# A change to a kernel

A Trainium2 kernel in raw Bass. Each change is traced through the code before it is run; then its result is given, and at the end why.

## The inputs

From the reference program:

~~~python
kernel_name = 'mk_flamingo_gated_d1_seqx_r4_21a56a'
~~~

The reference program's inputs, by name, type and shape:

~~~text
x: float32 [2, 1024, 256]
ctx_1024: float32 [2, 77, 256]
g_xattn: float32 [1]
g_ffn: float32 [1]
L0_xattn_Wq: float32 [256, 1024]
L0_xattn_Wkv: float32 [256, 2048]
L0_xattn_Wo: float32 [1024, 256]
L0_xattn_null_kv: float32 [2, 64]
L0_xattn_q_scale: float32 [64]
L0_xattn_k_scale: float32 [64]
L0_xattn_ln_in_g: float32 [256]
L0_xattn_ln_in_b: float32 [256]
L0_xattn_ln_ctx_g: float32 [256]
L0_xattn_ln_ctx_b: float32 [256]
L0_xattn_ln_out_g: float32 [256]
L0_xattn_ln_out_b: float32 [256]
L0_ffn_Wm: float32 [3072, 256]
L0_ffn_Wp: float32 [256, 3072]
L0_ffn_Wc1: float32 [64, 256]
L0_ffn_Wc2: float32 [3072, 64]
~~~

## The kernel

This version passes the check below. Parts that the changes do not touch are left out, as marked.

~~~python
from contextlib import ExitStack
import concourse.bass as bass
from concourse import mybir
F32 = mybir.dt.float32
F32R = mybir.dt.float32r
I32 = mybir.dt.int32
ALU = mybir.AluOpType
ACT = mybir.ActivationFunctionType
AX = mybir.AxisListType
P = 128
HEADS, HD = 16, 64
SCALE = 8.0
# ... lines 13 to 19 stand in the diff
        self.eng, self.sem, self.n = eng, sem, 0
    def put(self, instruction):
        self.n += 1
        instruction.then_inc(self.sem, 1)
# ... lines 24 to 37 stand in the diff
    B, N, D = x.shape
    J = ctx_in.shape[1]
    KEYS = J + 1
    PACK = HEADS * KEYS
    KT = (PACK + P - 1) // P
    PAIRS = HEADS // 2
    INNER = HEADS * HD
    TILES = B * N // P
    TPB = TILES // B
    CT = 4
    CW = CT * P
    CH = TILES // CT
    CPB = CH // B
    DK = D // P
# ... lines 52 to 67 left out
    with es:
        def sem(name):
            return es.enter_context(nc.semaphore(name))
# ... lines 71 to 89 left out
        part_i = place("part_i", [P, 1], I32)
        flag = place("flag", [1, 1], I32)
        G = place("G", [P, D], F32)
        TB = place("TB", [P, D], F32)
# ... lines 94 to 97 left out
        rows = place("rows", [7, D], F32, o_rows)
# ... lines 99 to 107 left out
        AB = DK * PACK * 4
# ... lines 109 to 117 left out
        Wqh = place("Wqh", [P, DK, INNER], F32R)
        Wql = place("Wql", [P, DK, INNER], F32R)
        o_end = top[0]
        o_sq = top[0]
        sq_a = place("sq_a", [P, INNER], F32)
# ... lines 123 to 134 left out
        sq = (sq_a, place("sq_b", [P, INNER], F32))
        wq_raw = place("wq_raw", [P, DK, INNER], F32, o_vw)
        Wkv_s = place("Wkv_s", [P, DK, 2 * INNER], F32, o_vw + 8192)
        wqT = place("wqT", [P, PAIRS, D], F32, o_vw + 3 * 8192)
        ksq = place("ksq", [KEYS, B, INNER], F32, o_vw + 4 * 8192)
        kn = place("kn", [KEYS, B, INNER], F32, o_a)
        cT = place("cT", [P, DK, B * J], F32, o_a + 2 * AB)
        cx = place("cx", [J, B, D], F32, o_a + 2 * AB + 2048)
        cz = place("cz", [J, B, D], F32, o_a + 2 * AB + 4096)
# ... lines 144 to 174 left out
        ps = es.enter_context(nc.psum_tensor("ps", [P, 8, 512], F32))
# ... lines 176 to 181 left out
        def cuts(t):
            return [slice(0, P), slice(P, D)] if t == TILES - 1 else [slice(0, D)]
# ... lines 184 to 187 left out
        def cols(name, n):
            col[name] = slice(used[0], used[0] + n)
# ... lines 190 to 193 left out
        gates = cols("gates", 2)
        tg = cols("tg", 2)
        par = cols("par", 14)
        in_gb = par.rearrange("p (k a) -> p a k", k=DK)[:, 0:2, :]
        cx_gb = par.rearrange("p (k a) -> p a k", k=DK)[:, 2:4, :]
# ... lines 199 to 202 left out
        mv_x = cols("mv_x", 2 * (TILES - CT)).rearrange("p (k s) -> p k s", k=TILES - CT)
        vr_x = cols("vr_x", 2 * (TILES - CT)).rearrange("p (s k) -> p s k", s=2)
        rs_all = cols("rs_all", B + TILES)
        nb_all = cols("nb_all", B + TILES)
        rs_x, nb_x = rs_all[:, B:], nb_all[:, B:]
# ... lines 208 to 237 left out
        TOK = CH * CW
        gx = later("gx", [P, DK, TOK])
# ... lines 240 to 247 left out
        gidx_i = later("gidx_i", [P, FULL], I32)
        gfid = later("gfid", [P, FTF])
        gfid_i = later("gfid_i", [P, FTF], I32)
        gones = later("gones", [P, P])
        gr = later("gr", [HID, B, P])
        gmask = later("gmask", [P, 4, B, FTF])
        g_act, g_hist, g_new, g_comb = (gmask[:, a].rearrange("p b j -> p (b j)") for a in range(4))
        gdiff = later("gdiff", [P, B * FTF])
        gck = later("gck", [P, FTF])
        grank = later("grank", [P, 2, FTF])
# ... lines 258 to 267 stand in the diff
        pool_chain, dve_chain, act_chain = sem("pool_chain"), sem("dve_chain"), sem("act_chain")
# ... lines 269 to 274 stand in the diff
            sem, ("pe_q", "squared", "ss_ready", "rq_max", "rq_guess", "rq_ready"))
        pe_scores, scaled, exped, den_ready, normed = map(
            sem, ("pe_scores", "scaled", "exped", "den_ready", "normed"))
        pe_pT, p_hi, p_lo = sem("pe_pT"), sem("p_hi"), sem("p_lo")
        pe_vw, o_copied, o_added, u_ready, x1_ready = map(sem, ("pe_vw", "o_copied", "o_added", "u_ready", "x1_ready"))
        var_ready, rs_guess, rs_ready = sem("var_ready"), sem("rs_guess"), sem("rs_ready")
        out_in = sem("out_in")
        gb_in, qk_ready, kss_ready, kr_guess = map(sem, ("gb_in", "qk_ready", "kss_ready", "kr_guess"))
        filled, pe_par, z_first = sem("filled"), sem("pe_par"), sem("z_first")
        wm_hi, wm_lo, wp_hi, wp_lo = map(sem, ("wm_hi", "wm_lo", "wp_hi", "wp_lo"))
        zf_ready, pe_cT, xc_hi, xc_lo = map(sem, ("zf_ready", "pe_cT", "xc_hi", "xc_lo"))
        pe_h, h_hi, h_lo, pe_y, y_ready = map(sem, ("pe_h", "h_hi", "h_lo", "pe_y", "y_ready"))
        y_scaled, y_added = sem("y_scaled"), sem("y_added")
        cz_ready, pe_czT, cT_ready, pe_k, k_copied, k_squared, khat_ready = map(
            sem, ("cz_ready", "pe_czT", "cT_ready", "pe_k", "k_copied", "k_squared", "khat_ready"))
        pe_kT, kb_put, pe_a, a_hi, a_lo = map(sem, ("pe_kT", "kb_put", "pe_a", "a_hi", "a_lo"))
        pe_v, vb_ready, nullv_put, pe_vwp, vw_hi, vw_lo = map(
            sem, ("pe_v", "vb_ready", "nullv_put", "pe_vwp", "vw_hi", "vw_lo"))
        search_pe, search_dve, ck_copied, flag_ready, wc_cut = map(
            sem, ("search_pe", "search_dve", "ck_copied", "flag_ready", "wc_cut"))
        g_w, g_h, g_relu, g_y, g_add, g_small, g_pe, g_copy, g_iota, g_out, g_sum, g_z, g_turn = map(
            sem, ("g_w", "g_h", "g_relu", "g_y", "g_add", "g_small", "g_pe", "g_copy", "g_iota", "g_out", "g_sum",
                  "g_z", "g_turn"))
        G_PE = 1 + 2 * B + 1
        G_SMALL = 2 + B + 3
        held = sem("held")
# ... lines 301 to 307 stand in the diff
        A_BANK = (7, 5, 6, 4, 7, 5, 6, 4, 7, 5, 6, 4)
        VWJ = [(b, m) for b in range(B) for m in range(0, KT, 2)]
        VW_BANK = [(2, 3)[n % 2] for n in range(len(VWJ))]
        QP = [(0, 1), (2, 3), (2, 3)] + [(0, 1)] * (TILES - 3)
        KTB = ((6, 4), (0, 1))
# ... lines 313 to 320 left out
        def kb_block(b, g, s):
            return KB[HD * s:HD * s + HD, b, 4 * g:4 * g + 4, KEYS * s:KEYS * s + KEYS]
        def kt_block(b, g, half):
            return ps[half, KTB[b][g], 0:4 * KEYS].rearrange("p (i j) -> p i j", i=4)
        block = es.enter_context(nc.Block())
        def general_dve(dve):
# ... lines 327 to 339 left out
            for t in range(TILES):
# ... lines 341 to 343 left out
                dve.tensor_copy(gx[:, :, P * t:P * t + P], ps[:, t % 2, 0:D].rearrange("p (k n) -> p k n", k=DK)).then_inc(g_z, 1)
# ... lines 345 to 352 left out
            with dve.Fori(0, 3) as s:
                at = [2]
                def do(ins):
                    at[0] += 1
                    ins.then_inc(g_sum, 1)
                    dve.wait_ge(g_sum, s * K + at[0])
                do(dve.memset(gn[:, :, :], 0.0))
                dve.memset(gs[:, 30:31], 0.0)
                with dve.Fori(0, FTF) as j:
                    n0 = CH * (s * FTF + j)
                    for c in range(CH):
# ... lines 364 to 366 left out
                        src = ps[:, 4 + 2 * (c % 2):6 + 2 * (c % 2), :]
                        dve.tensor_tensor(dst, dst, src, ALU.add).then_inc(g_add, 1)
# ... lines 369 to 372 left out
                for b in range(B):
                    do(dve.tensor_scalar(gr[:, b, :], ps[0:HID, 7, b:b + 1].to_broadcast([HID, P]), 0.0, None,
# ... lines 375 to 402 left out
                do(dve.scalar_tensor_tensor(gx[:, :, :], gx[:, :, :], done, gn[:, :, :], ALU.mult, ALU.add))
# ... lines 404 to 411 left out
            for t in range(TILES):
# ... lines 413 to 415 left out
                dve.scalar_tensor_tensor(gout[:, t // CT % 2, t % CT, :], ps[:, t % 2, 0:D], tg[:, 1:2],
                                         resid[:, t, :], ALU.mult, ALU.add).then_inc(g_out, 1)
        @block.sync
        def _(sp):
            def x_load(g):
# ... lines 421 to 434 stand in the diff
            sp.dma_start(wqT[:, :, :], WqT.rearrange("(i p) n -> p i n", p=P)).then_inc(wqT_in, 16)
            sp.dma_start(Wo_s[:, :, :], Wo.rearrange("(i p) n -> p i n", p=P)).then_inc(wo_in, 16)
            with nc.allow_non_contiguous_dma(reason="rows of parameters"):
                sp.dma_start(G[:, :], ln_out_g.partition_broadcast(P)).then_inc(out_in, 16)
                sp.dma_start(TB[:, :], ln_out_b.partition_broadcast(P)).then_inc(out_in, 16)
                for a in range(2):
                    sp.dma_start(w_c1[:, :, HID * a:HID * a + HID],
                                 Wc1T.rearrange("(k p) h -> p k h", p=P)).then_inc(wc_in, 16)
            x_load(2)
            x_load(3)
            sp.wait_ge(pe_vwp, len(VWJ))
            sp.dma_start(wp_raw[:, :, :], wp_v[:, 0:FT, :]).then_inc(wm_in, 16)
            sp.dma_start(wm_raw[:, :, :], wm_v[:, :, 0:ITER]).then_inc(wm_in, 16)
            sp.wait_ge(pe_vw, TILES)
            for a in range(2):
                sp.dma_start(w_c2[HID * a:HID * a + HID, :], Wc2T).then_inc(wc_in, 16)
            for c in range(CH - 1):
                sp.wait_ge(y_ready, min(CT * c + CT, 9))
                if c == 2:
                    sp.wait_ge(y_added, 3)
                sp.dma_start(ot[c], yo[:, c % 2, :, :]).then_inc(y_out[c], 16)
            c = CH - 1
            for k0, k1, n, done in ((0, CT - 1, 6, y_out[c]), (CT - 1, CT, 8, y_last)):
                sp.wait_ge(y_added, n)
                sp.dma_start(ot[c][:, k0:k1, :], yo[:, c % 2, k0:k1, :]).then_inc(done, 16)
            sp.wait_ge(flag_ready, 1)
            go = sp.value_load(flag[0:1, 0:1])
            with sp.If(go > 0):
                with sp.Fori(0, 3) as s:
                    with sp.Fori(0, FTF) as j:
                        sp.wait_ge(g_y, CH * (s * FTF + j) + CH)
                        sp.dma_start(gwm[:, :, :], wm_v[:, :, bass.ds(j * P, P)]).then_inc(g_w, 16)
                        sp.dma_start(gwp[:, :], WpT[bass.ds(j * P, P), :]).then_inc(g_w, 16)
                for c in range(CH):
                    sp.wait_ge(g_out, CT * c + CT)
                    sp.dma_start(ot[c], gout[:, c % 2, :, :]).then_inc(g_out2[c], 16)
                for c in range(CH):
                    sp.wait_ge(g_out2[c], 16)
            with sp.Else():
                sp.nop()
            sp.wait_ge(y_last, 16)
            for c in range(CH):
                sp.wait_ge(y_out[c], 16)
        @block.gpsimd
        def _(pool):
# ... lines 480 to 483 left out
            with nc.allow_non_contiguous_dma(reason="the null key for every head"):
                for b in range(B):
                    pool.dma_start(kn[J:KEYS, b, :].rearrange("o (h d) -> o h d", h=HEADS),
                                   null_kv[0:1, :].unsqueeze(1).to_broadcast([1, HEADS, HD])).then_inc(nullk_in, 16)
# ... lines 488 to 491 left out
            def xn_low(c):
                pool.wait_ge(xn_full, DK * c + DK)
# ... lines 494 to 496 left out
            def normalise(t):
                pool.wait_ge(den_ready, t + 1)
                pool.tensor_tensor(
                    E[:, t % 2, 0:PACK].rearrange("p (h j) -> p h j", h=HEADS),
                    E[:, t % 2, 0:PACK].rearrange("p (h j) -> p h j", h=HEADS),
                    rden[:, t % 2, :].unsqueeze(2).to_broadcast([P, HEADS, KEYS]),
                    ALU.mult).then_inc(normed, 1)
            def add_attention(s):
# ... lines 505 to 507 left out
                do(pool.tensor_tensor(u[:, s % 2, :], u[:, s % 2, :], G[:, :], ALU.mult))
                do(pool.tensor_tensor(u[:, s % 2, :], u[:, s % 2, :], TB[:, :], ALU.add))
                pool.tensor_tensor(resid[:, s, :], resid[:, s, :], u[:, s % 2, :],
                                   ALU.add).then_inc(x1_ready, 1)
            def quarters(n):
                return [slice(n // 4 * i, n // 4 * i + n // 4) for i in range(4)]
# ... lines 514 to 524 left out
            xn_low(0)
            pool.memset(VB[:, PAIRS - 2:, :, :], 0.0).then_inc(zeroed, 1)
            xn_low(1)
            do(pool.memset(ones_b[:, :], 0.0))
            for s in range(2):
                do(pool.memset(ones_b[HD * s:HD * s + HD, HD * s:HD * s + HD], 1.0))
# ... lines 531 to 546 stand in the diff
                    wp_low(0)
                    wp_low(1)
                if t in TURN:
                    xn_low(TURN[t])
                normalise(t)
                add_attention(t - 2)
            for t in range(TILES, TILES + 2):
                add_attention(t - 2)
            pool.wait_ge(wc_in, 16 * 4)
            thirds = [slice(ITER * n, ITER * n + ITER) for n in range(3)]
# ... lines 557 to 562 left out
            for t in range(9, TILES):
                for n, cut in enumerate(cuts(t)):
# ... lines 565 to 568 left out
            go = pool.value_load(flag[0:1, 0:1])
            with pool.If(go > 0):
                pool.iota(gidx_i[:, :], pattern=[[1, FULL]], base=0, channel_multiplier=0).then_inc(g_iota, 1)
                pool.iota(gfid_i[:, :], pattern=[[P, FTF]], base=0, channel_multiplier=1).then_inc(g_iota, 1)
                pool.wait_ge(g_iota, 3)
            with pool.Else():
# ... lines 575 to 588 stand in the diff
                    act.wait_ge(pe_xT, 2)
                for t in range(CT * g + k0, CT * g + k1):
                    act.activation(z[:, t % CT, :], resid[:, t, :], ACT.Identity, scale=rs_x[:, t:t + 1],
# ... lines 592 to 611 stand in the diff
            def squared_keys(b):
                act.wait_ge(k_copied, 2 * b + 2)
                act.wait_ge(nullk_in, 16 * B)
                act.activation(ksq[:, b, :], kn[:, b, :], ACT.Square).then_inc(k_squared, 1)
            def key_norms():
                act.wait_ge(kss_ready, 1)
                chain[0] += 1
                act.activation(krt, kss, ACT.Ln).then_inc(act_chain, 1)
                act.wait_ge(act_chain, chain[0])
                act.activation(krk, krt, ACT.Exp, scale=-0.5).then_inc(kr_guess, 1)
            def values(g):
# ... lines 623 to 625 left out
                src = ps[:, VBK[g], 0:n * B * J].rearrange("p (i b j) -> p i b j", i=n, b=B)
                for s in range(2):
                    half = slice(HD * s, HD * s + HD)
                    at = P + KEYS * s
                    act.activation(VB[half, i0:i0 + n, :, at:at + J], src[half, :, :, :], ACT.Copy).then_inc(vb_ready, 1)
            def key_blocks(b):
                act.wait_ge(zeroed, 1)
                act.wait_ge(qk_ready, 1)
                for g in range(2):
                    act.wait_ge(pe_kT, PAIRS * b + 4 * g + 4)
                    for s in range(2):
                        half = slice(HD * s, HD * s + HD)
                        act.activation(kb_block(b, g, s), kt_block(b, g, half), ACT.Copy,
                                       scale=qk[half, :]).then_inc(kb_put, 1)
# ... lines 640 to 650 left out
            def xn_high(c):
                act.wait_ge(xn_full, DK * c + DK)
                act.activation(xnh[c][:, :, :], xf[:, :, :], ACT.Copy).then_inc(xn_hi, 1)
            def squares(i):
# ... lines 655 to 657 left out
                b0 = QP[i][0]
                act.activation(sq[i % 2][:, :], ps[:, b0:b0 + 2, :].rearrange("p b n -> p (b n)"),
                               ACT.Square).then_inc(squared, 1)
            def query_norms(r):
                t0, t1 = RG[r]
                act.wait_ge(rq_max, r + 1)
                act.activation(rqt[:, 0:HEADS * (t1 - t0)], ss[:, HEADS * t0:HEADS * t1], ACT.Ln).then_inc(act_chain, 1)
                chain[0] += 1
                act.wait_ge(act_chain, chain[0])
                act.activation(rq[:, HEADS * t0:HEADS * t1], rqt[:, 0:HEADS * (t1 - t0)], ACT.Exp,
                               scale=-0.5).then_inc(rq_guess, 1)
            def row_norms(t):
                (n0, n1), par = norms(t), t % 2
                act.wait_ge(var_ready, t - 1)
                act.activation(rt_n[:, par, n0:n1], var_n[:, par, n0:n1], ACT.Ln).then_inc(act_chain, 1)
                chain[0] += 1
                act.wait_ge(act_chain, chain[0])
                act.activation(rs_n[:, t, n0:n1], rt_n[:, par, n0:n1], ACT.Exp, scale=-0.5).then_inc(rs_guess, 1)
            def exps(t):
                act.wait_ge(scaled, 3 * t + 3)
                act.activation(E[:, t % 2, 0:PACK], E[:, t % 2, 0:PACK], ACT.Exp).then_inc(exped, 1)
# ... lines 679 to 683 left out
            def norm_out(s):
# ... lines 685 to 691 left out
                act.activation(u[:, par, :], ob[:, par, :], ACT.Identity, scale=rs_n[:, t, 1:2],
                               bias=nb_n[:, t, 1:2]).then_inc(u_ready, 1)
            def norm_x(c):
                act.wait_ge(nbx_ready, 2)
                act.wait_ge(pe_xT, c - 1)
                for s in range(QT * c, QT * c + QT):
                    act.activation(z[:, s % CT, :], resid[:, s, :], ACT.Identity, scale=rs_x[:, s:s + 1],
                                   bias=nb_x[:, s:s + 1]).then_inc(z_more, 1)
# ... lines 700 to 708 left out
            def ffn_in(f, k0=0, k1=CT):
# ... lines 710 to 714 left out
                for k in range(k0, k1):
                    s = CT * f + k
                    act.activation(z[:, k, :], resid[:, s, :], ACT.Identity, scale=rs_f[:, s:s + 1],
                                   bias=nb_f[:, s:s + 1]).then_inc(zf_ready, 1)
# ... lines 719 to 725 left out
                act.activation(hh[f][:, j, :], ps[:, hidden_bank(n), :], ACT.Relu,
                               accum_out=hs[:, j, f:f + 1]).then_inc(h_hi, 1)
            def wm_high(h):
                act.wait_ge(wm_in, 32)
                act.wait_ge(pe_scores, 3 * 4)
                act.activation(Wmh[:, h, :], wm_raw[:, h, :], ACT.Copy).then_inc(wm_hi, 1)
# ... lines 732 to 750 stand in the diff
            squares(1)
            key_blocks(0)
            key_blocks(1)
# ... lines 754 to 759 stand in the diff
            values_out(0)
            first_z(1, 2, 4)
            for n in range(4, 7):
                a_high(n)
            values_out(1)
            a_high(7)
            xn_high(2)
# ... lines 767 to 770 left out
            xn_high(3)
# ... lines 772 to 775 left out
            squares(4)
            for n in range(5, 7):
                values_out(n)
            squares(5)
            norm_x(4)
# ... lines 781 to 786 stand in the diff
            squares(7)
            for t in range(1, TILES):
                n = {9: 0, 10: 4, 13: 8, 14: 12}.get(t)
                probs_high(t - 1, 0)
                probs_high(t - 1, 1)
# ... lines 792 to 803 left out
                if t in TURN:
                    xn_high(TURN[t])
# ... lines 806 to 856 left out
            for n, bank in enumerate((0, 5, 3)):
# ... lines 858 to 860 left out
            act.wait_ge(tanh_done, 1)
            for t in range(9, TILES):
# ... lines 863 to 865 left out
                for cut in cuts(t):
                    act.activation(yo[:, t // CT % 2, t % CT, cut], ps[:, y_bank(t), cut], ACT.Copy,
                                   scale=tg[:, 1:2]).then_inc(y_scaled, 1)
            act.wait_ge(flag_ready, 1)
            go = act.value_load(flag[0:1, 0:1])
            with act.If(go > 0):
                with act.Fori(0, 3) as s:
                    with act.Fori(0, FTF) as j:
                        for c in range(CH):
# ... lines 875 to 877 left out
                            act.activation(ghm[:, c, :], ps[:, c, :], ACT.Relu,
                                           scale=gmask[:, 0, c // CPB, bass.ds(j, 1)]).then_inc(g_relu, 1)
# ... lines 880 to 886 left out
        def _(dve):
            chain = Chain(dve, dve_chain)
            do, put = chain.do, chain.put
            def parameters():
                dve.wait_ge(pe_par, 1)
# ... lines 892 to 909 stand in the diff
                    put(dve.bn_stats(st_x[:, B + k, :], resid[:, k, :]))
            def first_norm():
                dve.wait_ge(dve_chain, chain.n)
# ... lines 913 to 919 stand in the diff
            def later_stats(g):
                t0, t1 = XG[g]
                dve.wait_ge(x_in[g], 16)
                for t in range(t0, t1):
                    put(dve.bn_stats(st_x[:, t - CT, :], resid[:, t, :]))
            def later_norm():
                n = TILES - CT
                dve.wait_ge(dve_chain, chain.n)
# ... lines 928 to 934 stand in the diff
                dve.wait_ge(pe_xT, c + 1)
                if c:
                    dve.wait_ge(xn_hi, c)
                    dve.wait_ge(xn_lo, c)
                for k in range(DK):
                    dve.tensor_scalar(xf[:, k, :], ps[:, XB[c], QW * k:QW * k + QW], in_gb[:, 0, k:k + 1],
                                      in_gb[:, 1, k:k + 1], ALU.mult, ALU.add).then_inc(xn_full, 1)
            def sum_squares(i):
                dve.wait_ge(squared, i + 1)
                dve.tensor_reduce(ss[:, HEADS * i:HEADS * i + HEADS], sq[i % 2][:, :].rearrange("p (h d) -> p h d", d=HD),
# ... lines 945 to 950 left out
            def query_norms(r):
                t0, t1 = RG[r]
                dve.wait_ge(rq_guess, r + 1)
                v, y, tt = ss[:, HEADS * t0:HEADS * t1], rq[:, HEADS * t0:HEADS * t1], rqt[:, 0:HEADS * (t1 - t0)]
                do(dve.tensor_tensor(tt, y, y, ALU.mult))
                do(dve.scalar_tensor_tensor(tt, tt, -0.5, v, ALU.mult, ALU.mult))
                dve.scalar_tensor_tensor(y, tt, 1.5, y, ALU.add, ALU.mult).then_inc(rq_ready, 1)
            def scale_scores(t, g):
                h0, n = SG[g]
                if g == 0:
                    dve.wait_ge(rq_ready, [i for i, (a, b) in enumerate(RG) if a <= t < b][0] + 1)
# ... lines 962 to 965 left out
                dve.tensor_tensor(
                    E[:, t % 2, KEYS * h0:KEYS * (h0 + n)].rearrange("p (h j) -> p h j", h=n),
                    ps[:, BS[g], 0:KEYS * n].rearrange("p (h j) -> p h j", h=n),
                    r.unsqueeze(2).to_broadcast([P, n, KEYS]), ALU.mult).then_inc(scaled, 1)
# ... lines 970 to 988 left out
            def variances(t):
                n0, n1 = norms(t)
                par = t % 2
                dve.tensor_scalar(var_n[:, par, n0:n1], mv_n[:, par, n0:n1, 1], LN_EPS, None,
                                  ALU.add).then_inc(var_ready, 1)
            def inverse_roots(t):
                n0, n1 = norms(t)
                par = t % 2
                y, v, tt = rs_n[:, t, n0:n1], var_n[:, par, n0:n1], rt_n[:, par, n0:n1]
                dve.wait_ge(rs_guess, t - 1)
                do(dve.tensor_tensor(tt, y, y, ALU.mult))
                do(dve.scalar_tensor_tensor(tt, tt, -0.5, v, ALU.mult, ALU.mult))
                do(dve.scalar_tensor_tensor(y, tt, 1.5, y, ALU.add, ALU.mult))
# ... lines 1002 to 1017 left out
            def null_values():
                dve.wait_ge(zeroed, 1 + PAIRS // 2)
                for s in range(2):
                    half = slice(HD * s, HD * s + HD)
                    at = P + KEYS * s + J
                    dve.tensor_copy(VB[half, :, :, at:at + 1].rearrange("p i b o -> p (i b) o"),
                                    nv[half, :].unsqueeze(1).to_broadcast([HD, PAIRS * B, 1])).then_inc(nullv_put, 1)
            def key_sums(b):
                dve.wait_ge(k_squared, b + 1)
                do(dve.tensor_reduce(
                    krt[:, HEADS * b:HEADS * b + HEADS], ksq[:, b, :].rearrange("p (h d) -> p h d", d=HD),
                    AX.X, ALU.add))
                if b == B - 1:
                    dve.tensor_scalar(kss, krt, NORM_EPS * NORM_EPS, None, ALU.max).then_inc(kss_ready, 1)
            def scale_keys():
# ... lines 1033 to 1036 left out
                for b in range(B):
                    kv = kn[:, b, :].rearrange("p (h d) -> p h d", d=HD)
                    dve.tensor_tensor(kv, kv, krk[:, HEADS * b:HEADS * b + HEADS].unsqueeze(2).to_broadcast(
                        [KEYS, HEADS, HD]), ALU.mult).then_inc(khat_ready, 1)
# ... lines 1041 to 1056 left out
            def add_ffn(t):
# ... lines 1058 to 1061 left out
                dve.scalar_tensor_tensor(yo[:, f % 2, k, :], ps[:, y_bank(t), 0:D], tg[:, 1:2],
                                         resid[:, t, :], ALU.mult, ALU.add).then_inc(y_ready, 1)
            def partition_ids():
                pid, thr = srch[:, 3:4], srch[:, 4:5]
                dve.memset(onec, 1.0).then_inc(filled, 1)
                dve.wait_ge(g_iota, 1)
                do(dve.tensor_copy(pid, part_i[:, :]))
                do(dve.tensor_scalar(thr, pid, SPREAD - 0.5, -float(SPREAD), ALU.is_gt, ALU.mult))
# ... lines 1070 to 1087 stand in the diff
            later_stats(2)
            null_values()
            sum_squares(1)
            later_stats(3)
            later_norm()
# ... lines 1093 to 1208 left out
            r_wide = r.unsqueeze(2).to_broadcast([P, B, SPREAD])
# ... lines 1210 to 1237 left out
            do(dve.tensor_scalar(need[0:1], ps[0:1, BC[1], 1:2], -float(FULL), float(FULL * B), ALU.mult, ALU.add))
# ... lines 1239 to 1246 left out
        def _(pe):
# ... lines 1248 to 1251 left out
            def turn_x(c):
# ... lines 1253 to 1256 left out
                if c == 1:
                    pe.wait_ge(qk_ready, 1)
# ... lines 1259 to 1269 left out
            def queries(i, halves=(0, 1)):
                c, k0 = i // QT, P * (i % QT)
                if 0 in halves:
# ... lines 1273 to 1277 left out
                    elif i == 1:
                        pe.wait_ge(k_copied, 4)
# ... lines 1280 to 1283 left out
                    elif i == 4:
                        pe.wait_ge(xn_full, DK * 4)
                    else:
                        pe.wait_ge(squared, i)
                if 1 in halves and i in (8, 10, 12):
                    pe.wait_ge(xn_full, DK * (6 + (i - 8) // 2))
                for n in halves:
                    for k in range(DK):
                        w = slice(512 * n, 512 * n + 512)
                        mm = three(ps[:, QP[i][n], :], xnh[c][:, k, k0:k0 + P], xnl[c][:, k, k0:k0 + P],
                                   Wqh[:, k, w], Wql[:, k, w], k == 0, k == DK - 1)
                if 1 in halves:
# ... lines 1296 to 1315 stand in the diff
                    mm.then_inc(pe_k, 1)
            def values():
# ... lines 1318 to 1326 stand in the diff
                            mm = pe.matmul(ps[:, VBK[g], B * J * i:B * J * i + B * J], Wkv_s[:, k, at:at + P],
                                           cT[:, k, :], start=k == 0, stop=k == DK - 1)
                    mm.then_inc(pe_v, 1)
            def key_turns(b):
                pe.wait_ge(khat_ready, b + 1)
# ... lines 1332 to 1342 stand in the diff
                b, k, g = AJ[n]
                i0, ni = VG[g]
                if n == 0:
# ... lines 1346 to 1353 stand in the diff
                    at = PAIRW * (i - i0)
                    mm = pe.matmul(ps[:, A_BANK[n], at:at + PAIRW], wqT[:, i, P * k:P * k + P], KB[:, b, i, :],
                                   start=True, stop=True)
                mm.then_inc(pe_a, 1)
            def values_times_wo(n):
                b, m = VWJ[n]
                if n == 0:
                    pe.wait_ge(vb_ready, 2 * len(VG))
                    pe.wait_ge(nullv_put, 2)
                    pe.wait_ge(wo_in, 16)
# ... lines 1364 to 1374 left out
            def scores(t, g):
# ... lines 1376 to 1382 left out
                w = slice(KEYS * h0, KEYS * (h0 + n))
# ... lines 1384 to 1401 left out
            def turn_probs(s, g):
# ... lines 1403 to 1405 left out
                if g == 0:
                    pe.wait_ge(normed, s + 1)
                    if s == 0:
                        pe.wait_ge(zeroed, 2 + PAIRS // 2)
                        pe.wait_ge(xn_full, DK * 5)
                    for f, after in enumerate((8, 12)):
# ... lines 1412 to 1432 left out
            def hidden_tile(n):
# ... lines 1434 to 1447 left out
                for k in range(DK):
                    w = slice(P * j, P * j + P)
# ... lines 1450 to 1452 left out
            def project(t, halves=(0, 1)):
                f, k = t // CT, t % CT
                if 0 not in halves:
# ... lines 1456 to 1460 left out
                if 0 not in halves:
# ... lines 1462 to 1472 left out
                for j in range(FT // 2 * halves[0], FT // 2 * (halves[-1] + 1)):
                    if t >= 8:
                        pe.wait_ge(h_lo, FT * f + j + 1)
                    w = slice(P * k, P * k + P)
                    mm = three(ps[:, y_bank(t), 0:D], hh[f][:, j, w], hl[f][:, j, w],
                               Wph[:, j, :], Wpl[:, j, :], j == 0, j == FT - 1)
                if 1 in halves:
                    mm.then_inc(pe_y, 1)
            def keep_busy(n):
# ... lines 1482 to 1495 stand in the diff
            queries(1)
            key_turns(0)
            key_turns(1)
            queries(2)
            for n in range(3):
# ... lines 1501 to 1579 left out
            def candidates():
                pe.wait_ge(search_dve, 3)
                pe.wait_ge(wc_cut, 3)
                for j, bank in enumerate((0, 1, 5, 6, 3, 4)):
                    w = slice(512 * j, 512 * j + 512)
# ... lines 1585 to 1601 left out
            pe.wait_ge(wc_in, 16 * 4)
# ... lines 1603 to 1620 left out
            with pe.If(go > 0):
# ... lines 1622 to 1626 left out
                with pe.Fori(0, 3) as s:
                    pe.wait_ge(g_small, s * G_SMALL + 1)
                    pe.sem_inc(held, 1)
                    with pe.Fori(0, FTF) as j:
# ... lines 1631 to 1633 left out
                        for c in range(CH):
                            for k in range(DK):
                                mm = pe.matmul(ps[:, c, :], gwm[:, k, :], gx[:, k, CW * c:CW * c + CW],
# ... lines 1637 to 1666 left out
                for t in range(TILES):
                    if t >= 2:
                        pe.wait_ge(g_out, t - 1)
                    for k in range(DK):
                        mm = pe.transpose(ps[:, t % 2, P * k:P * k + P], gx[:, k, P * t:P * t + P], ident[:, :])
# ... lines 1672 to 1700 left out
~~~

## The check

Each version is built for the chip and then run in the instruction-level simulator with its race detector on. The run must end, and the outputs must be finite and agree with the reference within bounds. A version can fail by a data race, a semaphore race, a deadlock, NaN or inf, wrong values, a read of memory that it has not written, or a refusal by the build. The simulator fills memory that was never written with NaN and refuses most reads of bytes that still belong to an earlier tile.

## Change 1, to the kernel above

~~~diff
--- before.py
+++ after.py
@@ -13,7 +13,6 @@
 LN_EPS = 1e-5
 NORM_EPS = 1e-12
 R = 0.7
-RSQRT_GUESS = float(0x5F3759DF)
 SPREAD = 64
 class Chain:
     def __init__(self, eng, sem):
@@ -24,14 +23,6 @@
     def do(self, instruction):
         self.put(instruction)
         self.eng.wait_ge(self.sem, self.n)
-def rsqrt(dve, do, y, v, t):
-    yi = y.bitcast(I32)
-    do(dve.tensor_scalar(yi, v.bitcast(I32), 1, None, ALU.arith_shift_right))
-    do(dve.tensor_scalar(yi, yi, -1.0, RSQRT_GUESS, ALU.mult, ALU.add))
-    for _ in range(3):
-        do(dve.tensor_tensor(t, y, y, ALU.mult))
-        do(dve.scalar_tensor_tensor(t, t, -0.5, v, ALU.mult, ALU.mult))
-        do(dve.scalar_tensor_tensor(y, t, 1.5, y, ALU.add, ALU.mult))
 def flamingo_block(nc, x, ctx_in, g_xattn, g_ffn, Wq, Wkv, Wo, null_kv, q_scale, k_scale,
                    ln_in_g, ln_in_b, ln_ctx_g, ln_ctx_b, ln_out_g, ln_out_b,
                    WmT, WpT, Wc1T, Wc2T, WqT, out):
@@ -258,10 +249,11 @@
         gs = later("gs", [P, 32])
         gout = later("gout", [P, 2, CT, D])
         x_in = [sem(f"x_in{g}") for g in range(len(XG))]
-        gate_in, wq_in, wk_in, wv_in, wo_in, wqT_in, ctx_dma, par_in, nullk_in, wm_in, wc_in = map(
-            sem, ("gate_in", "wq_in", "wk_in", "wv_in", "wo_in", "wqT_in", "ctx_dma", "par_in", "nullk_in", "wm_in",
+        gate_in, wq_in, wv_in, wo_in, wqT_in, ctx_dma, par_in, nullk_in, wm_in, wc_in = map(
+            sem, ("gate_in", "wq_in", "wv_in", "wo_in", "wqT_in", "ctx_dma", "par_in", "nullk_in", "wm_in",
                   "wc_in"))
         y_out = [sem(f"y_out{c}") for c in range(CH)]
+        wk_in = [sem(f"wk_in{n}") for n in range(2)]
         y_last = sem("y_last")
         consts = sem("consts")
         zeroed = sem("zeroed")
@@ -269,6 +261,7 @@
         tanh_done, g_done = sem("tanh_done"), sem("g_done")
         wq_hi, wq_lo = sem("wq_hi"), sem("wq_lo")
         nbc_ready = sem("nbc_ready")
+        lv_ready, lr_guess = sem("lv_ready"), sem("lr_guess")
         nbx_ready, z_ready, z_more, pe_xT, xn_full, xn_hi, xn_lo = map(
             sem, ("nbx_ready", "z_ready", "z_more", "pe_xT", "xn_full", "xn_hi", "xn_lo"))
         pe_q, squared, ss_ready, rq_max, rq_guess, rq_ready = map(
@@ -301,7 +294,7 @@
         g_out2 = [sem(f"g_out{c}") for c in range(CH)]
         SG = [(0, 6), (6, 5), (11, 5)]
         VG = [(0, 3), (3, 3), (6, 2)]
-        VBK = (4, 7, 5)
+        VBK = (5, 6, 4)
         PG = [(k0, min(k0 + 4, KT)) for k0 in range(0, KT, 4)]
         AG = len(VG)
         AJ = [(b, k, g) for b in range(B) for k in range(DK) for g in range(AG)]
@@ -421,14 +414,15 @@
                 t0, t1 = XG[g]
                 sp.dma_start(resid[:, t0:t1, :], xt[:, t0:t1, :]).then_inc(x_in[g], 16)
             sp.dma_start(cx[:, :, :], ctx_in.rearrange("b j d -> j b d")).then_inc(ctx_dma, 16)
+            twice = [(4, q_scale.rearrange("(o n) -> o n", o=1)), (5, k_scale.rearrange("(o n) -> o n", o=1)),
+                     (6, null_kv[1:2, :])]
+            for a, src in twice:
+                sp.dma_start(rows[a:a + 1, 0:P].rearrange("o (s n) -> o s n", s=2),
+                             src.unsqueeze(1).to_broadcast([1, 2, HD])).then_inc(par_in, 16)
+            wkv_v = Wkv.rearrange("(k p) n -> p k n", p=P)
+            sp.dma_start(Wkv_s[:, :, 0:512], wkv_v[:, :, 0:512]).then_inc(wk_in[0], 16)
             x_load(0)
-            for s in range(2):
-                half = slice(HD * s, HD * s + HD)
-                sp.dma_start(rows[4:5, half], q_scale.rearrange("(o n) -> o n", o=1)).then_inc(par_in, 16)
-                sp.dma_start(rows[5:6, half], k_scale.rearrange("(o n) -> o n", o=1)).then_inc(par_in, 16)
-                sp.dma_start(rows[6:7, half], null_kv[1:2, :]).then_inc(par_in, 16)
-            wkv_v = Wkv.rearrange("(k p) n -> p k n", p=P)
-            sp.dma_start(Wkv_s[:, :, 0:INNER], wkv_v[:, :, 0:INNER]).then_inc(wk_in, 16)
+            sp.dma_start(Wkv_s[:, :, 512:INNER], wkv_v[:, :, 512:INNER]).then_inc(wk_in[1], 16)
             sp.dma_start(wq_raw[:, :, :], Wq.rearrange("(k p) n -> p k n", p=P)).then_inc(wq_in, 16)
             sp.dma_start(Wkv_s[:, :, INNER:], wkv_v[:, :, INNER:]).then_inc(wv_in, 16)
             x_load(1)
@@ -531,16 +525,19 @@
             pool.iota(part_i[:, :], pattern=[[0, 1]], base=0, channel_multiplier=1).then_inc(g_iota, 1)
             xn_low(2)
             xn_low(3)
-            pool.wait_ge(tanh_done, 1)
-            pool.wait_ge(out_in, 16 * 2)
-            gx = tg[:, 0:1]
-            pool.tensor_scalar(G[:, :], G[:, :], gx, None, ALU.mult).then_inc(g_done, 1)
-            pool.tensor_scalar(TB[:, :], TB[:, :], gx, None, ALU.mult).then_inc(g_done, 1)
-            pool.wait_ge(g_done, 2)
             pool.wait_ge(pe_vwp, len(VWJ))
             pool.memset(E[:, :, PACK:], 0.0).then_inc(zeroed, 1)
             xn_low(4)
+            def gated_parameters():
+                pool.wait_ge(tanh_done, 1)
+                pool.wait_ge(out_in, 16 * 2)
+                gx = tg[:, 0:1]
+                pool.tensor_scalar(G[:, :], G[:, :], gx, None, ALU.mult).then_inc(g_done, 1)
+                pool.tensor_scalar(TB[:, :], TB[:, :], gx, None, ALU.mult).then_inc(g_done, 1)
+                pool.wait_ge(g_done, 2)
             for t in range(TILES):
+                if t == 1:
+                    gated_parameters()
                 if t in (6, 7):
                     wm_low(t - 6)
                 if t == 10:
@@ -575,14 +572,28 @@
                 pool.nop()
         @block.scalar
         def _(act):
+            for a, src in enumerate((ln_in_g, ln_in_b, ln_ctx_g, ln_ctx_b)):
+                act.dma_start(rows[a:a + 1, :], src.rearrange("(o n) -> o n", o=1)).then_inc(gb_in, 16)
             act.dma_start(gates[:, 0:1], g_xattn.partition_broadcast(P)).then_inc(gate_in, 16)
             act.dma_start(gates[:, 1:2], g_ffn.partition_broadcast(P)).then_inc(gate_in, 16)
-            for a, src in enumerate((ln_in_g, ln_in_b, ln_ctx_g, ln_ctx_b)):
-                act.dma_start(rows[a:a + 1, :], src.rearrange("(o n) -> o n", o=1)).then_inc(gb_in, 16)
-            act.wait_ge(gate_in, 16 * 2)
-            act.activation(tg, gates, ACT.Tanh).then_inc(tanh_done, 1)
             act.preload_act_table_set("natural_log_exp_and_others")
             chain = [0]
+            def tanh_of_gates():
+                act.wait_ge(gate_in, 16 * 2)
+                act.activation(tg, gates, ACT.Tanh).then_inc(tanh_done, 1)
+                act.preload_act_table_set("natural_log_exp_and_others")
+            def root_guess(n, y, v, tt):
+                act.wait_ge(lv_ready, n + 1)
+                act.activation(tt, v, ACT.Ln).then_inc(act_chain, 1)
+                chain[0] += 1
+                act.wait_ge(act_chain, chain[0])
+                act.activation(y, tt, ACT.Exp, scale=-0.5).then_inc(lr_guess, 1)
+            def context_norm():
+                root_guess(0, rs_all[0:J, 0:B], vr_x[0:J, 0, 0:B], vr_x[0:J, 1, 0:B])
+            def first_norm():
+                root_guess(1, rs_all[:, B:B + CT], vr_x[:, 0, B:B + CT], vr_x[:, 1, B:B + CT])
+            def later_norm():
+                root_guess(2, rs_x[:, CT:], vr_x[:, 0, :], vr_x[:, 1, :])
             def first_z(g, k0=0, k1=CT):
                 act.wait_ge(nbx_ready, g + 1)
                 if g:
@@ -592,20 +603,18 @@
                                    bias=nb_x[:, t:t + 1]).then_inc(z_first, 1)
             def context():
                 act.wait_ge(nbc_ready, 1)
-                for b in range(B):
-                    act.activation(cz[:, b, :], cx[:, b, :], ACT.Identity, scale=rs_all[0:J, b:b + 1],
-                                   bias=nb_all[0:J, b:b + 1]).then_inc(cz_ready, 1)
+                act.activation(cz[:, 0, :], cx[:, 0, :], ACT.Identity, scale=rs_all[0:J, 0:1],
+                               bias=nb_all[0:J, 0:1]).then_inc(cz_ready, 1)
             def context_turned():
                 act.wait_ge(qk_ready, 1)
                 act.wait_ge(pe_czT, 1)
-                for k in range(DK):
-                    act.activation(cT[:, k, :], ps[:, 5, B * J * k:B * J * k + B * J], ACT.Identity,
-                                   scale=cx_gb[:, 0, k:k + 1], bias=cx_gb[:, 1, k:k + 1]).then_inc(cT_ready, 1)
+                act.activation(cT[:, 0, :], ps[:, 5, 0:B * J], ACT.Identity,
+                               scale=cx_gb[:, 0, 0:1], bias=cx_gb[:, 1, 0:1]).then_inc(cT_ready, 1)
             def wq_high(k):
                 act.wait_ge(wq_in, 16)
                 act.activation(Wqh[:, k, :], wq_raw[:, k, :], ACT.Copy).then_inc(wq_hi, 1)
-            def keys(b):
-                for n in range(2):
+            def keys(b, halves=(0, 1)):
+                for n in halves:
                     act.wait_ge(pe_k, 2 * b + n + 1)
                     act.activation(kn[0:J, b, 512 * n:512 * n + 512], ps[0:J, KBK[b][n], :],
                                    ACT.Copy).then_inc(k_copied, 1)
@@ -732,19 +741,23 @@
             def wp_high(h):
                 act.wait_ge(pe_q, TILES)
                 act.activation(Wph[:, 4 * h:4 * h + 4, :], wp_raw[:, 4 * h:4 * h + 4, :], ACT.Copy).then_inc(wp_hi, 1)
+            context_norm()
             context()
             context_turned()
-            first_z(0)
+            keys(0, (0,))
+            first_norm()
+            first_z(0, 0, 2)
+            keys(0, (1,))
+            first_z(0, 2, 4)
+            squared_keys(0)
             wq_high(0)
             xn_high(0)
             wq_high(1)
-            keys(0)
-            squared_keys(0)
-            xn_high(1)
             keys(1)
             squared_keys(1)
             values(0)
             key_norms()
+            xn_high(1)
             values(1)
             squares(0)
             values(2)
@@ -754,6 +767,7 @@
             squares(2)
             for n in range(3):
                 a_high(n)
+            later_norm()
             first_z(1, 0, 2)
             squares(3)
             a_high(3)
@@ -781,6 +795,7 @@
             for n in range(7, 10):
                 values_out(n)
             squares(6)
+            tanh_of_gates()
             exps(0)
             xn_high(4)
             norm_x(5)
@@ -892,18 +907,31 @@
                 do(dve.tensor_copy(par[:, 0:11], ps[:, 7, 0:11]))
                 dve.tensor_scalar(qk, sc2[:, 0:1], sc2[:, 1:2], SCALE, ALU.mult, ALU.mult).then_inc(qk_ready, 1)
             def variances_in(b0, n):
-                do(dve.tensor_scalar(vr_x[:, 0, b0:b0 + n], mv_x[:, b0:b0 + n, 1], 1.0 + LN_EPS, LN_EPS * LN_EPS,
-                                     ALU.mult, ALU.add))
+                dve.tensor_scalar(vr_x[:, 0, b0:b0 + n], mv_x[:, b0:b0 + n, 1], 1.0 + LN_EPS, LN_EPS * LN_EPS,
+                                  ALU.mult, ALU.add).then_inc(lv_ready, 1)
+            def refine(n, y, v, tt):
+                dve.wait_ge(lr_guess, n + 1)
+                do(dve.tensor_tensor(tt, y, y, ALU.mult))
+                do(dve.scalar_tensor_tensor(tt, tt, -0.5, v, ALU.mult, ALU.mult))
+                do(dve.scalar_tensor_tensor(y, tt, 1.5, y, ALU.add, ALU.mult))
             def context_norm():
                 dve.wait_ge(ctx_dma, 16)
                 for b in range(B):
                     (put if b < B - 1 else do)(dve.bn_stats(st_x[0:J, b, :], cx[:, b, :]))
                 for b in range(B):
                     (put if b < B - 1 else do)(dve.bn_aggr(mv_x[0:J, b, :], st_x[0:J, b, :]))
-                do(dve.tensor_scalar(vr_x[0:J, 0, 0:B], mv_x[0:J, 0:B, 1], LN_EPS, None, ALU.add))
-                rsqrt(dve, do, rs_all[0:J, 0:B], vr_x[0:J, 0, 0:B], vr_x[0:J, 1, 0:B])
+                dve.tensor_scalar(vr_x[0:J, 0, 0:B], mv_x[0:J, 0:B, 1], LN_EPS, None, ALU.add).then_inc(lv_ready, 1)
+                refine(0, rs_all[0:J, 0:B], vr_x[0:J, 0, 0:B], vr_x[0:J, 1, 0:B])
                 dve.scalar_tensor_tensor(nb_all[0:J, 0:B], mv_x[0:J, 0:B, 0], -1.0, rs_all[0:J, 0:B],
                                          ALU.mult, ALU.mult).then_inc(nbc_ready, 1)
+                dve.wait_ge(nbc_ready, 1)
+                dve.tensor_scalar(cz[:, 1, :], cx[:, 1, :], rs_all[0:J, 1:2], nb_all[0:J, 1:2],
+                                  ALU.mult, ALU.add).then_inc(cz_ready, 1)
+            def context_turned():
+                dve.wait_ge(pe_czT, 1)
+                dve.wait_ge(qk_ready, 1)
+                dve.tensor_scalar(cT[:, 1, :], ps[:, 6, 0:B * J], cx_gb[:, 0, 1:2], cx_gb[:, 1, 1:2],
+                                  ALU.mult, ALU.add).then_inc(cT_ready, 1)
             def first_stats(k0, k1):
                 dve.wait_ge(x_in[0], 16)
                 for k in range(k0, k1):
@@ -913,7 +941,7 @@
                 for k in range(CT):
                     (put if k < CT - 1 else do)(dve.bn_aggr(mv_x[:, B + k, :], st_x[:, B + k, :]))
                 variances_in(B, CT)
-                rsqrt(dve, do, rs_all[:, B:B + CT], vr_x[:, 0, B:B + CT], vr_x[:, 1, B:B + CT])
+                refine(1, rs_all[:, B:B + CT], vr_x[:, 0, B:B + CT], vr_x[:, 1, B:B + CT])
                 dve.scalar_tensor_tensor(nb_all[:, B:B + CT], mv_x[:, B:B + CT, 0], -1.0, rs_all[:, B:B + CT],
                                          ALU.mult, ALU.mult).then_inc(nbx_ready, 1)
                 dve.wait_ge(nbx_ready, 1)
@@ -928,7 +956,7 @@
                 for k in range(n):
                     (put if k < n - 1 else do)(dve.bn_aggr(mv_x[:, k, :], st_x[:, k, :]))
                 variances_in(0, n)
-                rsqrt(dve, do, rs_x[:, CT:], vr_x[:, 0, :], vr_x[:, 1, :])
+                refine(2, rs_x[:, CT:], vr_x[:, 0, :], vr_x[:, 1, :])
                 dve.scalar_tensor_tensor(nb_x[:, CT:], mv_x[:, :, 0], -1.0, rs_x[:, CT:],
                                          ALU.mult, ALU.mult).then_inc(nbx_ready, 1)
             def xn_whole(c):
@@ -1070,18 +1098,18 @@
                 do(dve.tensor_tensor(srch[:, 10:11], pid, thr, ALU.add))
                 do(dve.tensor_scalar(pid, srch[:, 10:11], 1.0, None, ALU.add))
             context_norm()
-            first_stats(0, 2)
             parameters()
-            first_stats(2, CT)
+            context_turned()
+            first_stats(0, CT)
             first_norm()
             xn_whole(0)
+            key_sums(0)
             for h in range(DK):
                 dve.wait_ge(wq_hi, h + 1)
                 dve.tensor_tensor(Wql[:, h, :], wq_raw[:, h, :], Wqh[:, h, :].bitcast(F32),
                                   ALU.subtract).then_inc(wq_lo, 1)
+            key_sums(1)
             xn_whole(1)
-            key_sums(0)
-            key_sums(1)
             scale_keys()
             sum_squares(0)
             later_stats(1)
@@ -1296,20 +1324,20 @@
                     mm.then_inc(pe_q, 1)
             def turn_parameters():
                 pe.wait_ge(gb_in, 16 * 4)
-                pe.wait_ge(par_in, 16 * 6)
+                pe.wait_ge(par_in, 16 * 3)
                 pe.transpose(ps[:, 7, 0:7], rows[0:7, 0:P], ident[0:7, 0:7])
                 pe.transpose(ps[:, 7, 7:11], rows[0:4, P:2 * P], ident[0:4, 0:4]).then_inc(pe_par, 1)
             def context_turn():
                 pe.wait_ge(cz_ready, B)
                 for k in range(DK):
                     for b in range(B):
-                        mm = pe.transpose(ps[:, 5, J * (B * k + b):J * (B * k + b) + J],
+                        mm = pe.transpose(ps[:, 5 + k, J * b:J * b + J],
                                           cz[:, b, P * k:P * k + P], ident[0:J, 0:J])
                 mm.then_inc(pe_czT, 1)
             def keys(b):
                 pe.wait_ge(cT_ready, DK)
-                pe.wait_ge(wk_in, 16)
                 for n in range(2):
+                    pe.wait_ge(wk_in[n], 16)
                     for k in range(DK):
                         mm = pe.matmul(ps[0:J, KBK[b][n], :], cT[:, k, J * b:J * b + J],
                                        Wkv_s[:, k, 512 * n:512 * n + 512], start=k == 0, stop=k == DK - 1)
@@ -1318,9 +1346,9 @@
                 pe.wait_ge(wv_in, 16)
                 for g, (i0, n) in enumerate(VG):
                     if g < 2:
-                        pe.wait_ge(xn_full, DK * g + DK)
+                        pe.wait_ge(k_copied, g + 1)
                     else:
-                        pe.wait_ge(k_copied, 1)
+                        pe.wait_ge(xn_full, DK)
                     for i in range(n):
                         for k in range(DK):
                             at = INNER + P * (i0 + i)
@@ -1332,11 +1360,11 @@
                 for i in range(PAIRS):
                     if i == 0:
                         if b == 0:
-                            pe.wait_ge(k_copied, 2)
+                            pe.wait_ge(vb_ready, 4)
                         else:
                             pe.wait_ge(squared, 1)
                     elif i == 4 and b == 0:
-                        pe.wait_ge(vb_ready, 2)
+                        pe.wait_ge(vb_ready, 6)
                     pe.transpose(ps[:, KTB[b][i // 4], KEYS * (i % 4):KEYS * (i % 4) + KEYS],
                                  kn[:, b, P * i:P * i + P], ident[0:KEYS, 0:KEYS]).then_inc(pe_kT, 1)
             def wq_times_keys(n):
@@ -1346,8 +1374,8 @@
                     pe.wait_ge(wqT_in, 16)
                 if k == 0 and g == 0:
                     pe.wait_ge(kb_put, 4 * b + 4)
-                if n < 2:
-                    pe.wait_ge(vb_ready, 2 * n + 4)
+                if n == 0:
+                    pe.wait_ge(xn_full, DK * 2)
                 elif n >= 4:
                     pe.wait_ge(a_lo, n - 3)
                 for i in range(i0, i0 + ni):
@@ -1482,14 +1510,14 @@
                 for _ in range(n):
                     pe.transpose(ps[:, 0, 0:P], ident[:, :], ident[:, :])
             pe.wait_ge(consts, 1)
-            keep_busy(36)
+            keep_busy(26)
             turn_parameters()
-            keep_busy(4)
+            keep_busy(2)
             context_turn()
-            keep_busy(4)
+            keep_busy(2)
             keys(0)
+            keys(1)
             turn_x(0)
-            keys(1)
             turn_x(1)
             values()
             queries(0)
~~~

### Trace

1. Hunks in diff order.
- `rsqrt` and `RSQRT_GUESS` are removed.
- `wk_in` becomes two semaphores, and `lv_ready` and `lr_guess` are new.
- `VBK` goes from (4,7,5) to (5,6,4).
- SP: three broadcast row loads replace six, Wkv keys are split at column 512, and `x_load(0)` sits between the halves.
- Pool: the gating of `G` and `TB` moves to t == 1.
- ACT: gamma/beta DMAs come first, `tanh_of_gates` is later, `root_guess` gives Ln/Exp guesses, and one half each of cz and cT stays here. Keys are split by half and the order changes.
- DVE: `refine` replaces `rsqrt`. It takes cz[:,1] and cT[:,1], and the order changes.
- PE: `par_in` 3×16, context turn in banks 5 and 6, per-half `wk_in`, new waits in values, key turns and wq_times_keys, fewer busy transposes, and `keys(1)` before `turn_x(0)`.

2. Names. The `map` unpack has ten targets (gate, wq, wv, wo, wqT, ctx_dma, par, nullk, wm, wc) and ten strings. `wk_in` is a list, and its printed readers index it. All three printed `rsqrt` calls are replaced; hidden lines are not judged. The semaphore count grows by three.

3. Row loads. `rows[a:a+1, 0:P]` viewed as [1,2,64] takes a [1,64] source made [1,1,64] and broadcast to [1,2,64], so all 128 columns of rows 4, 5 and 6 are written. The repeat is in the source, and the destination names each element once. Three DMAs give 48, and PE waits `16 * 3`, the full total. Rows 0 to 3 come by ACT under `gb_in` 64. The transpose of `rows[0:7, 0:P]` therefore reads written bytes only.

4. Wkv. Columns 0:512 raise `wk_in[0]` and 512:1024 raise `wk_in[1]`. `keys` waits `wk_in[n]` before reading columns 512n onward. For b=1 both waits are already met.

5. Root handshake, first trip. DVE's last `bn_aggr` uses `do`, then the variance raises `lv_ready` to 1. ACT waits 1, writes tt by Ln, waits `act_chain`, writes y by Exp and raises `lr_guess` to 1. DVE waits 1 and rewrites tt. Is v visible to DVE's own later read? The `lr_guess` wait follows ACT's `lv_ready` wait, so yes. Trips 2 and 3 use values 2 and 3, with one producer each.

6. Does the third trip overwrite live data? `variances_in(0, n)` with n = 12 covers vr_x columns used before. ACT's reads ended before `lr_guess` 2, and DVE's own reads were waited through `do`. mv_x columns 0:6 were read by the nb instructions, which `nbc_ready` 1 and `nbx_ready` 1 close. Shapes are [J,2], [128,4] and [128,12] on both sides.

7. Accuracy. One Newton step squares the relative error of the Exp/Ln guess. The Trainium skill gives measured exp error of at most 165 ULP, about 2e-5, so the step lands near fp32 rounding for unit-scale variances. The set `natural_log_exp_and_others` is preloaded before the first Ln.

8. Context. DVE waits `nbc_ready` 1 before reading nb_all, then writes cz[:,1]; ACT writes cz[:,0]. PE waits `cz_ready` ≥ B = 2, the total from both engines, so neither alone meets it. k=0 goes to bank 5 and k=1 to bank 6. The increment rides on the last transpose, and the skill page on TensorE has matmuls complete in program order. ACT reads bank 5 and DVE bank 6, so no bank is shared. Gamma and beta for k=1 are par columns 9 and 10, inside the copied 0:11, and `qk_ready` orders them. `cT_ready` ≥ 2 precedes `keys(0)`.

9. Key and value banks. KBK and XB are in left-out lines. The old waits are consistent with KBK[0] = (5,6), KBK[1] = (2,3), XB[0] = 4 and XB[1] = 7. Under that:
- values g=0 in bank 5 waits `k_copied` 1.
- g=1 in bank 6 waits `k_copied` 2.
- g=2 in bank 4 waits `xn_full` DK, after DVE read bank 4.
The ACT copy order b0n0, b0n1, b1n0, b1n1 matches these values. `keys(1)` in banks 2 and 3 meets no earlier user.

10. Key turns. b=0, i=0 overwrites bank 6, last read by ACT `values(1)`; `vb_ready` 4 covers it, two increments per g. i=4 takes bank 4, read by `values(2)`, and `vb_ready` 6 covers that. b=1 uses banks 0 and 1 behind `squared` 1.

11. A products. n=0 writes bank 7, whose last reader is now `xn_whole(1)`; `xn_full` DK*2 closes it. The older `vb_ready` wait is gone for n=1: bank 5 was read by `values(0)`, and PE already passed `vb_ready` 6 in `key_turns(0)`. n=2 and 3 use banks 6 and 4, read by `key_blocks(0)`, and `kb_put` 4 at n=0 covers both. From n=4, `a_lo` applies as before.

12. Deadlock at the start. ACT: context_norm, context, context_turned, key half 0, first_norm, z 0–1, key half 1, z 2–3. DVE: context_norm, parameters, context_turned, stats, first_norm. PE: parameters, context turn, keys 0 and 1, turn_x. `qk_ready` comes from DVE parameters, which need only `pe_par`. Keys need both cT halves, then ACT gets `pe_k` 1. DVE `first_norm` waits `lr_guess` 2, which needs `pe_k` 1 only. No cycle appears.

13. Middle. DVE `key_sums(0)` needs ACT `squared_keys(0)`, issued before any wait on xn_full. ACT `xn_high(0)` needs `xn_whole(0)`, which is earlier on DVE. `key_sums(1)` needs `squared_keys(1)`, which needs `pe_k` 4. ACT `key_norms` needs `key_sums(1)`, now ahead of `xn_whole(1)`. `xn_high(1)` follows `key_norms`, so `scale_keys` gets its guess. `values(1)` precedes `squares(0)`, and `pe_v` 2 depends on neither of them.

14. Does `later_norm` on ACT, after `a_high(2)`, block DVE? DVE waits there for `lr_guess` 3. `a_high(0..2)` needs `pe_a` 3, which needs `kb_put` 4, `xn_full` 4 and queries(2). DVE has by then issued scale_keys, `sum_squares(0)` and `sum_squares(1)`, and printed PE waits for n < 4 name no `a_lo`. `first_z(1)` needed `nbx_ready` 2 at this same point already. The bodies of `a_high` and part of `queries` are left out.

15. Tanh. `tg` is written after squares(6). Pool waits `tanh_done` at t=1, before `add_attention(0)` at t=2; the guard for negative s is in left-out lines. ACT's tanh precedes `exps(0)`, so `normalise(0)` on Pool cannot hold it up. The Exp/Ln set is preloaded again after Tanh. A later DVE read of `tg` comes behind the attention sum, which lies after Pool's wait.

16. Aliasing. cx, cz and cT share space past `o_a + 2 * AB`. The new DVE accesses to cx and cz precede `cz_ready`, hence PE's chain through keys, `khat_ready` and `pe_a`, before A writes can land there. For cT[:,1] the same holds by `cT_ready`.

17. Weighing. No fault was found. The riskiest new access is the A product n=0 into bank 7, closed by `pe.wait_ge(xn_full, DK * 2)`, with key turns into bank 6 next, closed by `vb_ready` 4. What is left is doubt over the hidden bank tables. The forecast is a pass.

Verdict before the run: it passes the check (chance of passing: 86 in 100).

### Result

The version passed the check.

## Why change 1 passed

A near version failed with a semaphore race:

~~~text
SemaphoreRace: PE (I-2635) waits for semaphore $106 wk_in >= 16, which can be met by SP (I-151) (incremented it to 16) and also by SP (I-153) (incremented it to 32): on hardware the wait may pass after either.
~~~

From that version to this one:

~~~diff
--- before.py
+++ after.py
@@ -14,5 +14,4 @@
 NORM_EPS = 1e-12
 R = 0.7
-RSQRT_GUESS = float(0x5F3759DF)
 SPREAD = 64
 class Chain:
@@ -25,12 +24,4 @@
         self.put(instruction)
         self.eng.wait_ge(self.sem, self.n)
-def rsqrt(dve, do, y, v, t):
-    yi = y.bitcast(I32)
-    do(dve.tensor_scalar(yi, v.bitcast(I32), 1, None, ALU.arith_shift_right))
-    do(dve.tensor_scalar(yi, yi, -1.0, RSQRT_GUESS, ALU.mult, ALU.add))
-    for _ in range(3):
-        do(dve.tensor_tensor(t, y, y, ALU.mult))
-        do(dve.scalar_tensor_tensor(t, t, -0.5, v, ALU.mult, ALU.mult))
-        do(dve.scalar_tensor_tensor(y, t, 1.5, y, ALU.add, ALU.mult))
 def flamingo_block(nc, x, ctx_in, g_xattn, g_ffn, Wq, Wkv, Wo, null_kv, q_scale, k_scale,
                    ln_in_g, ln_in_b, ln_ctx_g, ln_ctx_b, ln_out_g, ln_out_b,
@@ -259,8 +250,9 @@
         gout = later("gout", [P, 2, CT, D])
         x_in = [sem(f"x_in{g}") for g in range(len(XG))]
-        gate_in, wq_in, wk_in, wv_in, wo_in, wqT_in, ctx_dma, par_in, nullk_in, wm_in, wc_in = map(
-            sem, ("gate_in", "wq_in", "wk_in", "wv_in", "wo_in", "wqT_in", "ctx_dma", "par_in", "nullk_in", "wm_in",
+        gate_in, wq_in, wv_in, wo_in, wqT_in, ctx_dma, par_in, nullk_in, wm_in, wc_in = map(
+            sem, ("gate_in", "wq_in", "wv_in", "wo_in", "wqT_in", "ctx_dma", "par_in", "nullk_in", "wm_in",
                   "wc_in"))
         y_out = [sem(f"y_out{c}") for c in range(CH)]
+        wk_in = [sem(f"wk_in{n}") for n in range(2)]
         y_last = sem("y_last")
         consts = sem("consts")
@@ -429,7 +421,7 @@
                              src.unsqueeze(1).to_broadcast([1, 2, HD])).then_inc(par_in, 16)
             wkv_v = Wkv.rearrange("(k p) n -> p k n", p=P)
-            sp.dma_start(Wkv_s[:, :, 0:512], wkv_v[:, :, 0:512]).then_inc(wk_in, 16)
+            sp.dma_start(Wkv_s[:, :, 0:512], wkv_v[:, :, 0:512]).then_inc(wk_in[0], 16)
             x_load(0)
-            sp.dma_start(Wkv_s[:, :, 512:INNER], wkv_v[:, :, 512:INNER]).then_inc(wk_in, 16)
+            sp.dma_start(Wkv_s[:, :, 512:INNER], wkv_v[:, :, 512:INNER]).then_inc(wk_in[1], 16)
             sp.dma_start(wq_raw[:, :, :], Wq.rearrange("(k p) n -> p k n", p=P)).then_inc(wq_in, 16)
             sp.dma_start(Wkv_s[:, :, INNER:], wkv_v[:, :, INNER:]).then_inc(wv_in, 16)
@@ -1346,5 +1338,5 @@
                 pe.wait_ge(cT_ready, DK)
                 for n in range(2):
-                    pe.wait_ge(wk_in, 16 * n + 16)
+                    pe.wait_ge(wk_in[n], 16)
                     for k in range(DK):
                         mm = pe.matmul(ps[0:J, KBK[b][n], :], cT[:, k, J * b:J * b + J],
~~~

The first key matmul is the delicate place. Wkv's key columns now arrive by two DMAs, `Wkv_s[:, :, 0:512]` and `Wkv_s[:, :, 512:INNER]`, with `x_load(0)` issued between them. PE reads half n behind `pe.wait_ge(wk_in[n], 16)`. Each semaphore has one producer DMA, so 16 can only mean that this half has landed.

The near version raised one `wk_in` from both DMAs and waited `16 * n + 16`. For n = 0 that is 16, and the message says that I-151 (to 16) or I-153 (to 32) can meet it. Nothing orders the two completions, although both are issued from SP. The Trainium skill's DMA page gives the rule: completion is not FIFO per issuing engine, and two DMAs in flight on one semaphore can fill each other's count. The wait could then pass while columns 0:512 are still partly unwritten. That consequence on a chip is not run.

Shared totals elsewhere are sound because the whole sum is awaited: `par_in` 16 * 3 for three DMAs, and `gb_in` 16 * 4 for four.

The trace in hindsight. The forecast was right. Step 4 decides it: it pairs each half with its own `wk_in[n]`. It does not say why one shared counter would fail, and step 17 ranks the bank 7 product as the riskiest access instead, so the real risk is closed without being named. Step 9 rests on inferred values of `KBK` and `XB`, which steps 10 and 11 also use. Step 7 bounds only Exp's error, not Ln's. Steps 14, 15 and 16 lean on left-out bodies, guards or offsets. The pass settles these doubts for the simulator's run, including the start-up order and the bank reuse; it settles nothing about the chip.

To carry over. When one load is split into several DMAs whose parts are awaited separately, check that each partial wait has its own semaphore, or that every increment it does not count is ordered after the wait or after the increments it counts; with the DMAs in flight together, a shared one is sound only if the wait asks for the full total.
